# Moving the one-hot transposes within the expert layer's TensorE schedule and PSUM plan, and refolding the phase encoding with one constant sine scale

A Trainium2 kernel in raw Bass, reviewed for correctness before it was run.

## The reference

~~~python
import numpy as np
import jax
import jax.numpy as jnp
def _softmax(x, axis=-1):
    return jax.nn.softmax(x, axis=axis)
def _gelu(x):
    return jax.nn.gelu(x, approximate=True)
def _silu(x):
    return jax.nn.silu(x)
def _sigmoid(x):
    return jax.nn.sigmoid(x)
def _layernorm(x, axis=-1, eps=1e-05):
    m = jnp.mean(x, axis=axis, keepdims=True)
    v = jnp.var(x, axis=axis, keepdims=True)
    return (x - m) / jnp.sqrt(v + eps)
def _scatter_add(tgt, idx, src, axis=0):
    return tgt.at[idx].add(src)
def _segment_sum(src, seg, n):
    return jax.ops.segment_sum(src, seg, n)
kernel_name = 'mk_audio_tower_d2_tok_audfeat256_r4_16f496'
def setup_inputs(seed: int=0):
    np.random.seed(seed)
    _w = jnp.asarray
    def _rec_inputs():
        import jax
        import jax.numpy as jnp
        _rk = jax.random.key(seed)
        x = -0.000392918 + 0.999932 * jax.random.normal(jax.random.fold_in(_rk, 1), (64, 375, 16), jnp.float32)
        return x
    x = _rec_inputs()
    def _L0_tok_setup():
        import jax, jax.numpy as jnp
        import numpy as np
        PATCH = 16
        STRIDE = 8
        EPS = 1e-05
        key = jax.random.key(seed)
        k1, k2, k3 = jax.random.split(key, 3)
        B, S, F, D = (128, 2048, 16, 64)
        in_dim = F * PATCH
        x = jax.random.normal(k1, (B, S, F), dtype=jnp.float32)
        bound = 1.0 / np.sqrt(in_dim)
        W = jax.random.uniform(k2, (D, in_dim), minval=-bound, maxval=bound, dtype=jnp.float32)
        b = jax.random.uniform(k3, (D,), minval=-bound, maxval=bound, dtype=jnp.float32)
        gamma = jnp.ones((D,), dtype=jnp.float32)
        beta = jnp.zeros((D,), dtype=jnp.float32)
        return {'x': x, 'W': W, 'b': b, 'gamma': gamma, 'beta': beta}
    _L0_tok_all = _L0_tok_setup()
    _L0_tok_in = {k: v for k, v in _L0_tok_all.items() if k in ('W', 'b', 'gamma', 'beta')}
    del _L0_tok_all
    def _L0_attn_setup():
        import jax, jax.numpy as jnp
        import numpy as np
        BN_EPS = 1e-05
        key = jax.random.key(seed)
        ks = jax.random.split(key, 12)
        B, N, d_e, d_a = (16, 512, 64, 64)
        s_e = 1.0 / np.sqrt(d_e)
        return {'x': jax.random.normal(ks[0], (B, N, d_e), dtype=jnp.float32), 'Wq': jax.random.uniform(ks[1], (d_e, d_a), jnp.float32, -s_e, s_e), 'bq': jax.random.uniform(ks[2], (d_a,), jnp.float32, -s_e, s_e), 'Wk': jax.random.uniform(ks[3], (d_e, d_a), jnp.float32, -s_e, s_e), 'bk': jax.random.uniform(ks[4], (d_a,), jnp.float32, -s_e, s_e), 'Wv': jax.random.uniform(ks[5], (d_e, d_e), jnp.float32, -s_e, s_e), 'bv': jax.random.uniform(ks[6], (d_e,), jnp.float32, -s_e, s_e), 'Wl': jax.random.uniform(ks[7], (d_e, d_e), jnp.float32, -s_e, s_e), 'bl': jax.random.uniform(ks[8], (d_e,), jnp.float32, -s_e, s_e), 'gamma': jnp.ones((d_e,), jnp.float32), 'beta': jnp.zeros((d_e,), jnp.float32)}
    _L0_attn_all = _L0_attn_setup()
    _L0_attn_in = {k: v for k, v in _L0_attn_all.items() if k in ('Wq', 'bq', 'Wk', 'bk', 'Wv', 'bv', 'Wl', 'bl', 'gamma', 'beta')}
    del _L0_attn_all
    def _L0_ffn_setup():
        import jax, jax.numpy as jnp
        import numpy as np
        B, K, D = (128, 16, 64)
        E = 32
        H = int(D * 0.25)
        key = jax.random.key(seed)
        ks = jax.random.split(key, 7)
        d_rs = D ** (-0.5)
        h_rs = H ** (-0.5)
        x = jax.random.normal(ks[0], (B, K, D), dtype=jnp.float32)
        router_w = jax.random.uniform(ks[1], (E, D), jnp.float32, -d_rs, d_rs)
        router_b = jax.random.uniform(ks[2], (E,), jnp.float32, -d_rs, d_rs)
        W1 = jax.random.uniform(ks[3], (E, D, H), jnp.float32, -h_rs, h_rs)
        b1 = jax.random.uniform(ks[4], (E, H), jnp.float32, -h_rs, h_rs)
        W2 = jax.random.uniform(ks[5], (E, H, D), jnp.float32, -d_rs, d_rs)
        b2 = jax.random.uniform(ks[6], (E, D), jnp.float32, -d_rs, d_rs)
        return {'x': x, 'router_w': router_w, 'router_b': router_b, 'W1': W1, 'b1': b1, 'W2': W2, 'b2': b2}
    _L0_ffn_all = _L0_ffn_setup()
    _L0_ffn_in = {k: v for k, v in _L0_ffn_all.items() if k in ('router_w', 'router_b', 'W1', 'b1', 'W2', 'b2')}
    del _L0_ffn_all
    def _L1_attn_setup():
        import jax, jax.numpy as jnp
        import numpy as np
        import math
        PI = math.pi
        def _encode_phase(x, w1, b1, w2, b2):
            h = jnp.tanh(jnp.einsum('bld,ed->ble', x, w1) + b1)
            return jnp.tanh(jnp.einsum('bld,kd->blk', h, w2) + b2) * PI
        key = jax.random.key(seed)
        ks = jax.random.split(key, 12)
        B, L, D, K = (2, 512, 64, 32)
        s = 0.02
        return {'x': jax.random.normal(ks[0], (B, L, D), dtype=jnp.float32), 'kw1': jax.random.normal(ks[1], (D, D), dtype=jnp.float32) * s, 'kb1': jnp.zeros((D,), dtype=jnp.float32), 'kw2': jax.random.normal(ks[2], (K, D), dtype=jnp.float32) * s, 'kb2': jnp.zeros((K,), dtype=jnp.float32), 'qw1': jax.random.normal(ks[3], (D, D), dtype=jnp.float32) * s, 'qb1': jnp.zeros((D,), dtype=jnp.float32), 'qw2': jax.random.normal(ks[4], (K, D), dtype=jnp.float32) * s, 'qb2': jnp.zeros((K,), dtype=jnp.float32), 'vw': jax.random.normal(ks[5], (D, D), dtype=jnp.float32) * s, 'vb': jnp.zeros((D,), dtype=jnp.float32)}
    _L1_attn_all = _L1_attn_setup()
    _L1_attn_in = {k: v for k, v in _L1_attn_all.items() if k in ('kw1', 'kb1', 'kw2', 'kb2', 'qw1', 'qb1', 'qw2', 'qb2', 'vw', 'vb')}
    del _L1_attn_all
    def _L1_ffn_setup():
        import jax, jax.numpy as jnp
        import numpy as np
        B, A = (1024, 8)
        IN, OUT = (64, 64)
        SH1, SH2 = (64, 128)
        EH1, EH2 = (128, 64)
        E, TOPK = (4, 2)
        def _shared_mlp(x, W1, b1, W2, b2, W3, b3):
            h = jax.nn.relu(x @ W1 + b1)
            h = jax.nn.relu(h @ W2 + b2)
            return h @ W3 + b3
        def _experts_mlp(x, eW1, eb1, eW2, eb2, eW3, eb3):
            h = jax.nn.relu(jnp.einsum('baf,efh->ebah', x, eW1) + eb1[:, None, None, :])
            h = jax.nn.relu(jnp.einsum('ebah,ehg->ebag', h, eW2) + eb2[:, None, None, :])
            o = jnp.einsum('ebag,ego->ebao', h, eW3) + eb3[:, None, None, :]
            return jnp.moveaxis(o, 0, -1)
        key = jax.random.key(seed)
        ks = jax.random.split(key, 16)
        s = 0.05
        return {'x': jax.random.normal(ks[0], (B, A, IN), jnp.float32), 'sW1': jax.random.normal(ks[1], (IN, SH1), jnp.float32) * s, 'sb1': jnp.zeros((SH1,), jnp.float32), 'sW2': jax.random.normal(ks[2], (SH1, SH2), jnp.float32) * s, 'sb2': jnp.zeros((SH2,), jnp.float32), 'sW3': jax.random.normal(ks[3], (SH2, OUT), jnp.float32) * s, 'sb3': jnp.zeros((OUT,), jnp.float32), 'eW1': jax.random.normal(ks[4], (E, IN, EH1), jnp.float32) * s, 'eb1': jnp.zeros((E, EH1), jnp.float32), 'eW2': jax.random.normal(ks[5], (E, EH1, EH2), jnp.float32) * s, 'eb2': jnp.zeros((E, EH2), jnp.float32), 'eW3': jax.random.normal(ks[6], (E, EH2, OUT), jnp.float32) * s, 'eb3': jnp.zeros((E, OUT), jnp.float32), 'gW': jax.random.normal(ks[7], (IN, E), jnp.float32) * s, 'gb': jnp.zeros((E,), jnp.float32)}
    _L1_ffn_all = _L1_ffn_setup()
    _L1_ffn_in = {k: v for k, v in _L1_ffn_all.items() if k in ('sW1', 'sb1', 'sW2', 'sb2', 'sW3', 'sb3', 'eW1', 'eb1', 'eW2', 'eb2', 'eW3', 'eb3', 'gW', 'gb')}
    del _L1_ffn_all
    return {'x': x, 'L0_tok_W': _L0_tok_in['W'], 'L0_tok_b': _L0_tok_in['b'], 'L0_tok_gamma': _L0_tok_in['gamma'], 'L0_tok_beta': _L0_tok_in['beta'], 'L0_attn_Wq': _L0_attn_in['Wq'], 'L0_attn_bq': _L0_attn_in['bq'], 'L0_attn_Wk': _L0_attn_in['Wk'], 'L0_attn_bk': _L0_attn_in['bk'], 'L0_attn_Wv': _L0_attn_in['Wv'], 'L0_attn_bv': _L0_attn_in['bv'], 'L0_attn_Wl': _L0_attn_in['Wl'], 'L0_attn_bl': _L0_attn_in['bl'], 'L0_attn_gamma': _L0_attn_in['gamma'], 'L0_attn_beta': _L0_attn_in['beta'], 'L0_ffn_router_w': _L0_ffn_in['router_w'], 'L0_ffn_router_b': _L0_ffn_in['router_b'], 'L0_ffn_W1': _L0_ffn_in['W1'], 'L0_ffn_b1': _L0_ffn_in['b1'], 'L0_ffn_W2': _L0_ffn_in['W2'], 'L0_ffn_b2': _L0_ffn_in['b2'], 'L1_attn_kw1': _L1_attn_in['kw1'], 'L1_attn_kb1': _L1_attn_in['kb1'], 'L1_attn_kw2': _L1_attn_in['kw2'], 'L1_attn_kb2': _L1_attn_in['kb2'], 'L1_attn_qw1': _L1_attn_in['qw1'], 'L1_attn_qb1': _L1_attn_in['qb1'], 'L1_attn_qw2': _L1_attn_in['qw2'], 'L1_attn_qb2': _L1_attn_in['qb2'], 'L1_attn_vw': _L1_attn_in['vw'], 'L1_attn_vb': _L1_attn_in['vb'], 'L1_ffn_sW1': _L1_ffn_in['sW1'], 'L1_ffn_sb1': _L1_ffn_in['sb1'], 'L1_ffn_sW2': _L1_ffn_in['sW2'], 'L1_ffn_sb2': _L1_ffn_in['sb2'], 'L1_ffn_sW3': _L1_ffn_in['sW3'], 'L1_ffn_sb3': _L1_ffn_in['sb3'], 'L1_ffn_eW1': _L1_ffn_in['eW1'], 'L1_ffn_eb1': _L1_ffn_in['eb1'], 'L1_ffn_eW2': _L1_ffn_in['eW2'], 'L1_ffn_eb2': _L1_ffn_in['eb2'], 'L1_ffn_eW3': _L1_ffn_in['eW3'], 'L1_ffn_eb3': _L1_ffn_in['eb3'], 'L1_ffn_gW': _L1_ffn_in['gW'], 'L1_ffn_gb': _L1_ffn_in['gb']}
def reference(x, L0_tok_W, L0_tok_b, L0_tok_gamma, L0_tok_beta, L0_attn_Wq, L0_attn_bq, L0_attn_Wk, L0_attn_bk, L0_attn_Wv, L0_attn_bv, L0_attn_Wl, L0_attn_bl, L0_attn_gamma, L0_attn_beta, L0_ffn_router_w, L0_ffn_router_b, L0_ffn_W1, L0_ffn_b1, L0_ffn_W2, L0_ffn_b2, L1_attn_kw1, L1_attn_kb1, L1_attn_kw2, L1_attn_kb2, L1_attn_qw1, L1_attn_qb1, L1_attn_qw2, L1_attn_qb2, L1_attn_vw, L1_attn_vb, L1_ffn_sW1, L1_ffn_sb1, L1_ffn_sW2, L1_ffn_sb2, L1_ffn_sW3, L1_ffn_sb3, L1_ffn_eW1, L1_ffn_eb1, L1_ffn_eW2, L1_ffn_eb2, L1_ffn_eW3, L1_ffn_eb3, L1_ffn_gW, L1_ffn_gb):
    import jax
    import jax.numpy as jnp
    def _L0_tok_ref(x, W, b, gamma, beta):
        import jax, jax.numpy as jnp
        import numpy as np
        PATCH = 16
        STRIDE = 8
        EPS = 1e-05
        B, S, F = x.shape
        starts = jnp.arange(0, S - PATCH + 1, STRIDE)
        idx = starts[:, None] + jnp.arange(PATCH)[None, :]
        patches = x[:, idx, :].reshape(B, idx.shape[0], PATCH * F)
        y = jnp.einsum('bpi,di->bpd', patches, W) + b
        mu = jnp.mean(y, axis=-1, keepdims=True)
        var = jnp.mean(jnp.square(y - mu), axis=-1, keepdims=True)
        return (y - mu) * jax.lax.rsqrt(var + EPS) * gamma + beta
    def _L0_attn_ref(x, Wq, bq, Wk, bk, Wv, bv, Wl, bl, gamma, beta):
        import jax, jax.numpy as jnp
        import numpy as np
        BN_EPS = 1e-05
        q = x @ Wq + bq
        k = x @ Wk + bk
        v = x @ Wv + bv
        d_a = q.shape[-1]
        score = jnp.einsum('bnd,bmd->bnm', q, k) / jnp.asarray(d_a, q.dtype)
        score = jax.nn.softmax(score, axis=2)
        attn = jnp.einsum('bnm,bmd->bnd', score, v)
        h = attn @ Wl + bl
        mean = jnp.mean(h, axis=(0, 1))
        var = jnp.mean((h - mean) ** 2, axis=(0, 1))
        y = jax.nn.relu((h - mean) * jax.lax.rsqrt(var + BN_EPS) * gamma + beta)
        return y + x
    def _L0_ffn_ref(x, router_w, router_b, W1, b1, W2, b2):
        import jax, jax.numpy as jnp
        import numpy as np
        B, K, D = (128, 16, 64)
        E = 32
        H = int(D * 0.25)
        xf = x.reshape(-1, D)
        logits = xf @ router_w.T + router_b
        idx = jnp.argmax(logits, axis=-1)
        w1t = jnp.take(W1, idx, axis=0)
        h = jnp.einsum('nd,ndh->nh', xf, w1t) + jnp.take(b1, idx, axis=0)
        h = jax.nn.relu(h)
        w2t = jnp.take(W2, idx, axis=0)
        out = jnp.einsum('nh,nhd->nd', h, w2t) + jnp.take(b2, idx, axis=0)
        out = jax.nn.relu(out)
        return out.reshape(x.shape)
    def _L1_attn_ref(x, kw1, kb1, kw2, kb2, qw1, qb1, qw2, qb2, vw, vb):
        import jax, jax.numpy as jnp
        import numpy as np
        import math
        PI = math.pi
        def _encode_phase(x, w1, b1, w2, b2):
            h = jnp.tanh(jnp.einsum('bld,ed->ble', x, w1) + b1)
            return jnp.tanh(jnp.einsum('bld,kd->blk', h, w2) + b2) * PI
        B, L, D = x.shape
        key_phase = _encode_phase(x, kw1, kb1, kw2, kb2)
        query_phase = _encode_phase(x, qw1, qb1, qw2, qb2)
        K = key_phase.shape[-1]
        value = jnp.einsum('bld,ed->ble', x, vw) + vb
        cos_k = jnp.cos(key_phase)[..., None]
        sin_k = jnp.sin(key_phase)[..., None]
        v_exp = value[:, :, None, :]
        mem_real = jnp.cumsum(cos_k * v_exp, axis=1)
        mem_imag = jnp.cumsum(sin_k * v_exp, axis=1)
        cos_q = jnp.cos(query_phase)[..., None]
        sin_q = jnp.sin(query_phase)[..., None]
        retrieved = jnp.sum(mem_real * cos_q + mem_imag * sin_q, axis=2)
        positions = jnp.arange(1, L + 1, dtype=x.dtype)
        norm = jnp.sqrt(positions * K)[None, :, None]
        return retrieved / norm
    def _L1_ffn_ref(x, sW1, sb1, sW2, sb2, sW3, sb3, eW1, eb1, eW2, eb2, eW3, eb3, gW, gb):
        import jax, jax.numpy as jnp
        import numpy as np
        B, A = (1024, 8)
        IN, OUT = (64, 64)
        SH1, SH2 = (64, 128)
        EH1, EH2 = (128, 64)
        E, TOPK = (4, 2)
        def _shared_mlp(x, W1, b1, W2, b2, W3, b3):
            h = jax.nn.relu(x @ W1 + b1)
            h = jax.nn.relu(h @ W2 + b2)
            return h @ W3 + b3
        def _experts_mlp(x, eW1, eb1, eW2, eb2, eW3, eb3):
            h = jax.nn.relu(jnp.einsum('baf,efh->ebah', x, eW1) + eb1[:, None, None, :])
            h = jax.nn.relu(jnp.einsum('ebah,ehg->ebag', h, eW2) + eb2[:, None, None, :])
            o = jnp.einsum('ebag,ego->ebao', h, eW3) + eb3[:, None, None, :]
            return jnp.moveaxis(o, 0, -1)
        all_out = _experts_mlp(x, eW1, eb1, eW2, eb2, eW3, eb3)
        shared = _shared_mlp(x, sW1, sb1, sW2, sb2, sW3, sb3)
        gates = jax.nn.softmax(x @ gW + gb, axis=-1)
        topv, topi = jax.lax.top_k(gates, TOPK)
        topw = jax.nn.softmax(topv, axis=-1)
        sel = jnp.take_along_axis(all_out, topi[:, :, None, :], axis=-1)
        gated = jnp.sum(sel * topw[:, :, None, :], axis=-1)
        return shared + gated
    h = _L0_tok_ref(x, L0_tok_W, L0_tok_b, L0_tok_gamma, L0_tok_beta)
    h = h + _L0_attn_ref(_layernorm(h, axis=-1), L0_attn_Wq, L0_attn_bq, L0_attn_Wk, L0_attn_bk, L0_attn_Wv, L0_attn_bv, L0_attn_Wl, L0_attn_bl, L0_attn_gamma, L0_attn_beta)
    h = h + _L0_ffn_ref(_layernorm(h, axis=-1), L0_ffn_router_w, L0_ffn_router_b, L0_ffn_W1, L0_ffn_b1, L0_ffn_W2, L0_ffn_b2)
    h = h + _L1_attn_ref(_layernorm(h, axis=-1), L1_attn_kw1, L1_attn_kb1, L1_attn_kw2, L1_attn_kb2, L1_attn_qw1, L1_attn_qb1, L1_attn_qw2, L1_attn_qb2, L1_attn_vw, L1_attn_vb)
    h = h + _L1_ffn_ref(_layernorm(h, axis=-1), L1_ffn_sW1, L1_ffn_sb1, L1_ffn_sW2, L1_ffn_sb2, L1_ffn_sW3, L1_ffn_sb3, L1_ffn_eW1, L1_ffn_eb1, L1_ffn_eW2, L1_ffn_eb2, L1_ffn_eW3, L1_ffn_eb3, L1_ffn_gW, L1_ffn_gb)
    return h
_drawn_inputs = setup_inputs
def setup_inputs(seed=0):
    import zlib
    import numpy as np
    out = dict(_drawn_inputs(seed))
    spreads = {'L0_tok_gamma': (1.0, 0.2),
     'L0_tok_beta': (0.0, 0.1),
     'L0_attn_gamma': (1.0, 0.2),
     'L0_attn_beta': (0.0, 0.1),
     'L1_attn_kb1': (0.0, 0.8),
     'L1_attn_kb2': (0.0, 0.393),
     'L1_attn_qb1': (0.0, 0.8),
     'L1_attn_qb2': (0.0, 0.1),
     'L1_attn_vb': (0.0, 0.1),
     'L1_ffn_sb1': (0.0, 0.8),
     'L1_ffn_sb2': (0.0, 0.73),
     'L1_ffn_sb3': (0.0, 0.8),
     'L1_ffn_eb1': (0.0, 0.8),
     'L1_ffn_eb2': (0.0, 0.8),
     'L1_ffn_eb3': (0.0, 1.37),
     'L1_ffn_gb': (0.0, 0.8)}
    factors = {'L0_attn_Wq': 3.452,
     'L0_attn_bq': 8.0,
     'L0_attn_Wk': 3.44,
     'L0_attn_bk': 64.0,
     'L0_attn_bv': 64.0,
     'L0_attn_bl': 64.0,
     'L0_ffn_b1': 8.0,
     'L0_ffn_b2': 3.435,
     'L1_attn_kw1': 8.0,
     'L1_attn_kw2': 8.0,
     'L1_attn_qw1': 8.0,
     'L1_attn_qw2': 8.0,
     'L1_ffn_sW1': 6.244,
     'L1_ffn_sW2': 5.419,
     'L1_ffn_sW3': 3.558,
     'L1_ffn_eW1': 7.7,
     'L1_ffn_eW2': 7.319,
     'L1_ffn_eW3': 5.33,
     'L1_ffn_gW': 3.376}
    for name, (base, spread) in spreads.items():
        noise = np.random.default_rng([zlib.crc32(name.encode()), seed]).standard_normal(out[name].shape)
        drawn = base * np.exp(spread * noise) if base else spread * noise
        out[name] = jnp.asarray(drawn.astype(out[name].dtype))
    for name, factor in factors.items():
        out[name] = (out[name] * factor).astype(out[name].dtype)
    return out
~~~

## The kernel before

This version passed the check below.

Parts that the change does not touch are left out, as marked.

~~~python
from contextlib import ExitStack
import numpy as np
import concourse.bass as bass
from concourse import mybir
B, SEQ, FEAT = 64, 375, 16
PATCH, STRIDE, D = 16, 8, 64
TOK = (SEQ - PATCH) // STRIDE + 1
BLOCKS = TOK + PATCH // STRIDE - 1
P = 128
HALVES = P // D
HB = B // HALVES
CHUNKS = 4
CB = HB // CHUNKS
CW = CB * TOK
PADW = CW + D - TOK
CJ = CB // 2
TT = 60
NT = CW // (2 * TT)
NE, NH = 32, 16
MT = NE * NH // P
KP = 32
SH1, SH2, EH1, EH2, EX = 64, 128, 128, 64, 4
BANKS = 8
BIG = 2.0 ** 100
EPS = 1e-5
F32 = mybir.dt.float32
F32R = mybir.dt.float32r
BF16 = mybir.dt.bfloat16
ALU = mybir.AluOpType
ACT = mybir.ActivationFunctionType
LN_EXP = "natural_log_exp_and_others"
AX = mybir.AxisListType
PACK = [
    ("tokW", PATCH * FEAT), ("center", P), ("tokb", 1), ("tokg", 1), ("tokbeta", 1),
    ("mean", P), ("Wq", P), ("Wk", P), ("Wv", P), ("Wl", P), ("bq", 1), ("bk", 1), ("bv", 1), ("bl", 1),
    ("bng", 1), ("bnb", 1), ("avg", P), ("ident", P),
    ("router", HALVES * NE), ("routerb", HALVES * NE), ("one", D), ("rank", HALVES * NE),
    ("W1", MT * P), ("M1", HALVES * MT * P), ("W2", MT * D), ("B2", P),
    ("kw1", P), ("qw1", P), ("kw2", P), ("qw2", P), ("vw", P), ("vb", CB * D), ("causal", TOK),
    ("kb1", 1), ("qb1", 1), ("kb2", 1), ("qb2", 1), ("fold", 1), ("sscale", 1), ("sbias", 1),
    ("gW", HALVES * EX), ("gb", HALVES * EX), ("grank", HALVES * EX),
    ("sW1", P), ("sW2", HALVES * P), ("sW3", D), ("eW1", EX * P), ("eW2", EX * D),
    ("eW3", 2 * D), ("eB3", P), ("gsel", HALVES * 2 * P),
    ("sb1", 1), ("sb2", 1), ("sb3", 1), ("eb1", EX), ("eb2", 2),
]
COL, WIDTH = {}, dict(PACK)
_at = 0
for _n, _w in PACK:
    COL[_n] = _at
    _at += _w
PACKW = _at
CUT1 = COL["mean"]
CUT2 = COL["router"]
HID_ACT, HID_DVE = (0, 1, 3, 5, 6), (2, 4, 7)
BN_AFTER = 2
AHEAD = (6, 3, 2, 2)
def live(c):
    return 0 <= c < CHUNKS
def psum_plan():
    plan, uses, release, count = {}, [0] * BANKS, [0] * BANKS, 0
    def fill(tile, hold=8):
        nonlocal count
        b = release.index(min(release))
        plan[tile] = (b, uses[b])
        uses[b] += 1
        release[b] = count + hold
        count += 1
    fill("setup", 1)
    for s in range(CHUNKS + 9):
        for tile, behind, hold in (("tok", 0, 12), ("var0", 1, 4), ("cen1", 2, 12), ("var1", 3, 4), ("q", 4, 4),
                                   ("k", 4, 5), ("s", 5, 7), ("v", 5, 5), ("pta", 7, 5), ("ptb", 7, 5),
                                   ("pv", 8, 5), ("wl", 9, 5)):
            if live(s - behind):
                fill((tile, s - behind), hold)
    for c in range(CHUNKS):
        if c == BN_AFTER:
            fill("bn1", 4)
        fill(("cen2", c), 12)
    for s in range(CHUNKS + 4):
        for tile, behind, hold in (("var2", 1, 3), ("lg", 4, 3)):
            if live(s - behind):
                fill((tile, s - behind), hold)
    for c in range(CHUNKS + 5):
        if live(c):
            for i in range(HALVES * MT):
                if c == 0 and i == AHEAD[0]:
                    fill(("oh", 0), 3)
                fill(("hid", c, i))
            if live(c + 1):
                fill(("oh", c + 1), 4)
        if live(c - 1):
            fill(("moe", c - 1), 6)
        if live(c - 2):
            fill(("cen3", c - 2), 16)
        if live(c - 3):
            fill(("var3", c - 3), 4)
        if live(c - 5):
            fill(("k1", c - 5), 6), fill(("q1", c - 5), 6)
        if c == 6:
            fill(("v3", 0), 5)
    for c in range(CHUNKS):
        fill(("k2", c)), fill(("q2", c))
    for c in range(1, CHUNKS):
        fill(("v3", c), 5)
    for s in range(CHUNKS + 4):
        for tile, behind, hold in (("st", 0, 4), ("ret", 1, 4), ("cen4", 2, 9), ("var4", 3, 3), ("s1", 4, 4)):
            if tile == "s1" and s == 4:
                fill("gate", 12)
            if live(s - behind):
                fill((tile, s - behind), hold)
    for c in range(CHUNKS):
        fill(("s2a", c)), fill(("s2b", c))
    for c in range(CHUNKS + 1):
        if live(c):
            for i in range(HALVES * EX):
                fill(("e1", c, i))
        if c == 1:
            fill(("gt", 0), 3)
        if live(c) and c:
            fill(("gt", c), 3)
        if c:
            for i in range(4):
                fill(("e2", c - 1, i)), fill(("g", c - 1, i))
            fill(("fin", c - 1))
    return plan
def audio_tower_kernel(nc, xblk, wpack, out):
    plan = psum_plan()
    each = range(CHUNKS)
    with ExitStack() as ctx:
        def sb(name, *free, dt=F32):
            return ctx.enter_context(nc.sbuf_tensor(name, [P, *free], dt))
        def sem(name):
            return ctx.enter_context(nc.semaphore(name))
        bank = [ctx.enter_context(nc.psum_tensor(f"bank{i}", [P, 512], F32)) for i in range(BANKS)]
        filled = [sem(f"filled{i}") for i in range(BANKS)]
        drained = [sem(f"drained{i}") for i in range(BANKS)]
        GT = CHUNKS * NT * HALVES
        W = sb("W", PACKW)
        X = sb("X", CHUNKS, HALVES, CB, BLOCKS)
# ... lines 140 to 192 left out
        e2 = diag[:, :, :, :, :].rearrange("p c b h t -> p (c b h t)").rearrange("p (u i n) -> p u i n", u=2, i=4)
        def w(name, lo=0, n=None, rows=slice(0, P)):
            n = WIDTH[name] if n is None else n
            return W[rows, COL[name] + lo:COL[name] + lo + n]
# ... lines 197 to 199 left out
        CONSTANTS = 9
# ... lines 201 to 214 left out
        gate_step, gate_exp, gp_ready = sem("gate_step"), sem("gate_exp"), sem("gp_ready")
        def ps(tile, rows=slice(0, P), n=CW):
            return bank[plan[tile][0]][rows, 0:n]
        def claim(pe, tile):
# ... lines 219 to 255 left out
        def _(pe):
# ... lines 257 to 356 left out
            for s in range(CHUNKS + 4):
# ... lines 358 to 362 left out
                if live(s - 4):
# ... lines 364 to 367 left out
                    for r in range(2):
                        mm(ps(t, half[r], NT * HALVES * NE).rearrange("p (u g) -> p u g", u=NT), w("one"),
                           w("routerb").rearrange("p (o g) -> p o g", o=1).broadcast_to([P, NT, HALVES * NE]),
                           start=True, stop=False)
                    for i in range(2 * NT):
                        u, r = i // 2, i % 2
                        last = mm(bank[plan[t][0]][half[r], u * HALVES * NE:(u + 1) * HALVES * NE],
                                  x2[:, c, i * TT:i * TT + D], w("router"), start=False, stop=(i >= 2 * NT - 2))
                    last.then_inc(full(t), 1)
            def one_hot_rows(c):
                t = ("oh", c)
                pe.wait_ge(oh_ready, c + 1)
                claim(pe, t)
                for u in range(NT):
                    for r in range(2):
                        last = mm(bank[plan[t][0]][half[r], 2 * u * TT:2 * (u + 1) * TT], onehot[:, c % 2, u, :],
                                  ident_b[:, :].rearrange("p (s t) -> p s t", s=2)[:, :, 0:TT], start=True, stop=True)
                last.then_inc(full(t), 1)
            def hidden(c, i):
                t = ("hid", c, i)
                claim(pe, t)
                for r in range(2):
                    mm(ps(t), w1s[:, r, i % MT, :], xs[:, i // MT, c, :], start=(r == 0), stop=False)
            def hidden_own(c, i):
                t = ("hid", c, i)
                mm(ps(t), m1s[:, i, :], ohT[:, c, :], start=False, stop=True).then_inc(full(t), 1)
            for c in range(CHUNKS + 5):
                if live(c):
                    pe.wait_ge(weights_split, SPLITS1)
                    pe.wait_ge(split_moved[c], 64)
                    for i in range(AHEAD[c]):
                        hidden(c, i)
                    if c == 0:
                        one_hot_rows(0)
                    evacuated(pe, ("oh", c))
                    for i in range(HALVES * MT):
                        if i >= AHEAD[c]:
                            hidden(c, i)
                        hidden_own(c, i)
                    if live(c + 1):
                        one_hot_rows(c + 1)
                if live(c - 1):
                    t = ("moe", c - 1)
                    claim(pe, t)
                    mm(ps(t), b2s[:, :], ohT[:, c - 1, :], start=True, stop=False)
                    for m in range(MT):
                        for h in range(HALVES):
                            evacuated(pe, ("hid", c - 1, h * MT + m))
                            last = mm(ps(t, half[h]), w("W2", m * D, D), hid[:, (c - 1) % 2, h * MT + m, :],
                               start=False, stop=(m == MT - 1))
                    last.then_inc(full(t), 1)
                if live(c - 2):
                    evacuated(pe, ("moe", c - 2))
                    centre(3, h2, c - 2)
                if live(c - 3):
                    variance(3, c - 3)
                if live(c - 5):
                    evacuated(pe, ("cen3", c - 5))
                    for n in ("k1", "q1"):
                        t = (n, c - 5)
                        claim(pe, t)
                        mm(ps(t), w(n[0] + "w1"), x3[:, c - 5, 0:CW], start=True, stop=True).then_inc(full(t), 1)
                    if c == 6:
                        values(("v3", 0), x3, "vw")
            for c in each:
                for n, first_layer, src in (("k2", "k1", k1), ("q2", "q1", q1)):
                    evacuated(pe, (first_layer, c))
                    claim(pe, (n, c))
# ... lines 436 to 438 left out
            for s in range(CHUNKS + 4):
                if live(s):
                    pe.wait_ge(kf_ready, s + 1)
                    pe.wait_ge(qf_ready, s + 1)
                    products(("st", s), kf, diag)
                if live(s - 1):
                    evacuated(pe, ("v3", s - 1))
# ... lines 446 to 452 left out
                if live(s - 4):
# ... lines 454 to 457 left out
                    for i in range(2 * NT):
                        u, r = i // 2, i % 2
                        at0 = (c * NT + u) * HALVES * EX
                        last = mm(bank[plan["gate"][0]][half[r], at0:at0 + HALVES * EX], x4[:, c, i * TT:i * TT + D],
                                  w("gW"), start=True, stop=True)
                    if c == CHUNKS - 1:
# ... lines 464 to 471 left out
            for c in range(CHUNKS + 1):
# ... lines 473 to 489 left out
                if c:
                    evacuated(pe, ("gt", c - 1))
                    for i in range(4):
# ... lines 493 to 495 left out
                        for j in range(2):
                            x = 2 * pair + j
                            evacuated(pe, ("e1", c - 1, h * EX + x))
                            last = mm(ps(t, half[j]), w("eW2", x * D, D), hid[:, (c - 1) % 2, h * EX + x, :],
                                      start=True, stop=True)
                        last.then_inc(full(t), 1)
# ... lines 502 to 518 left out
        def _(act):
            f = nc.scalar.activation
            def square(i, tile, c, bias=0.0):
                arrived(act, (tile, c))
                f(sq[:, c, :], ps((tile, c)), ACT.Square, bias=bias).then_inc(sq_ready[i], 1)
            def log_variance(i, c):
                t = (f"var{i}", c)
                arrived(act, t)
                f(lnv[:, c, :], ps(t), ACT.Ln, bias=eps[:, 0:1]).then_inc(free(t), 1)
            def deviation(i, c):
                evacuated(act, (f"var{i}", c))
                f(rstd[:, c, :], lnv[:, c, :], ACT.Exp, scale=-0.5).then_inc(rstd_ready[i], 1)
            def split_hi(x, tile, c):
                evacuated(act, (tile, c))
# ... lines 533 to 537 left out
            for s in range(CHUNKS + 9):
# ... lines 539 to 550 left out
                if live(s - 4):
                    c = s - 4
                    act.wait_ge(w_loaded[1], 16)
                    arrived(act, ("q", c))
                    f(q[:, c, 0:CW], ps(("q", c)), ACT.Identity, bias=w("bq")).then_inc(free(("q", c)), 1)
                if live(s - 5):
                    c = s - 5
                    evacuated(act, ("s", c))
                    f(e[:, c, 0:CW], e[:, c, 0:CW], ACT.Exp, scale=1.0 / D).then_inc(e_ready, 1)
                    arrived(act, ("v", c))
                    f(v[:, c].rearrange("p j h d -> p (j h d)"), ps(("v", c), n=CB * D), ACT.Copy)\
                        .then_inc(free(("v", c)), 1)
                if live(s - 7):
                    c = s - 7
                    arrived(act, ("pta", c))
                    for r in range(2):
                        rows = slice(D * r, D * r + TOK)
                        last = f(pT[rows, c, 0:4, r, :],
                                 bank[plan[("pta", c)][0]][rows, :].rearrange("p (g s n) -> p g s n", s=2, n=D)[:, :, r, 0:TOK],
                                 ACT.Copy)
                    last.then_inc(free(("pta", c)), 1)
                if live(s - 9):
                    c = s - 9
                    arrived(act, ("wl", c))
                    f(hl[:, c, 0:CW], ps(("wl", c)), ACT.Identity, bias=w("bl")).then_inc(free(("wl", c)), 1)
            act.wait_ge(bn_step, 4)
            f(bn[:, 5:6], bank[plan["bn1"][0]][:, 1:2], ACT.Ln, bias=bn[:, 4:5]).then_inc(free("bn1"), 1)
            evacuated(act, "bn1")
            f(bn[:, 6:7], bn[:, 5:6], ACT.Exp, scale=-0.5).then_inc(bn_rstd, 1)
            act.wait_ge(bn_step, 6)
            act.wait_ge(stats_ready, CHUNKS)
            for c in each:
                f(hl[:, c, 0:CW], hl[:, c, 0:CW], ACT.Relu, bias=bn[:, 8:9], scale=bn[:, 7:8]).then_inc(y_ready, 1)
            for s in range(CHUNKS + 4):
                if live(s):
# ... lines 586 to 594 left out
                    f(lg[:, c].rearrange("p g e -> p (g e)"), ps(("lg", c), n=NT * HALVES * NE), ACT.Copy)\
                        .then_inc(free(("lg", c)), 1)
            for c in range(CHUNKS + 4):
                if live(c):
                    if c >= 2:
                        arrived(act, ("moe", c - 2))
                    for i in HID_ACT:
                        t = ("hid", c, i)
                        arrived(act, t)
                        f(hid[:, c % 2, i, :], ps(t), ACT.Relu).then_inc(free(t), 1)
                if live(c - 2):
                    square(3, "cen3", c - 2)
                if live(c - 3):
                    log_variance(3, c - 3)
                    deviation(3, c - 3)
            act.preload_act_table(ACT.Tanh)
            for c in each:
                for n, dst in (("k1", k1), ("q1", q1)):
                    arrived(act, (n, c))
                    f(dst[:, c, 0:CW], ps((n, c)), ACT.Tanh, bias=w(n[0] + "b1")).then_inc(free((n, c)), 1)
            for c in each:
                for n, dst in (("k2", kf), ("q2", qf)):
                    arrived(act, (n, c))
                    f(dst[:, c, 0:CW], ps((n, c)), ACT.Tanh, bias=w(n[0] + "b2")).then_inc(free((n, c)), 1)
            act.preload_act_table(ACT.Sin)
            for c in each:
                act.wait_ge(k_folded, c + 1)
                f(kf[:, c, 0:CW], kf[:, c, 0:CW], ACT.Sin, bias=w("sbias"), scale=w("sscale")).then_inc(kf_ready, 1)
                act.wait_ge(q_folded, c + 1)
                for h in range(HALVES):
                    last = f(diag[half[h], c, :, h, :], qf[half[h], c, 0:CW].rearrange("p (b t) -> p b t", t=TOK),
                             ACT.Sin, bias=w("sbias", rows=half[h]), scale=w("sscale", rows=half[h]))
                last.then_inc(qf_ready, 1)
            act.preload_act_table_set(LN_EXP)
            for s in range(2, CHUNKS + 4):
                if live(s - 2):
                    square(4, "cen4", s - 2)
                if live(s - 3):
                    log_variance(4, s - 3)
                    deviation(4, s - 3)
                if live(s - 4):
                    c = s - 4
                    split_hi(x4, "cen4", c)
                    arrived(act, ("s1", c))
                    f(s1[:, c, :], ps(("s1", c)), ACT.Relu, bias=w("sb1")).then_inc(free(("s1", c)), 1)
            act.wait_ge(gate_step, 2)
            f(ga[:, :, :], gl[:, :, :], ACT.Exp).then_inc(gate_exp, 1)
            for c in each:
                for h, n in enumerate(("s2a", "s2b")):
                    arrived(act, (n, c))
                    f(s2[h][:, c, :], ps((n, c)), ACT.Relu, bias=w("sb2")).then_inc(free((n, c)), 1)
            act.wait_ge(gate_step, 17)
            f(gs[:, 5, :], gs[:, 4, :], ACT.Exp).then_inc(gate_exp, 1)
            for c in range(CHUNKS + 1):
                if c < CHUNKS:
                    if c >= 2:
                        arrived(act, ("e2", c - 2, 3))
                    for i in range(0, HALVES * EX, 2):
                        t = ("e1", c, i)
                        arrived(act, t)
                        f(hid[:, c % 2, i, :], ps(t), ACT.Relu, bias=w("eb1", i % EX, 1)).then_inc(free(t), 1)
                if c:
                    for i in range(4):
                        t = ("e2", c - 1, i)
                        arrived(act, t)
                        if c >= 3:
                            evacuated(act, ("g", c - 3, i))
                        f(e2[:, (c - 1) % 2, i, :], ps(t), ACT.Relu, bias=w("eb2", i % 2, 1)).then_inc(free(t), 1)
        @block.gpsimd
        def _(pool):
# ... lines 665 to 675 left out
            for c in each:
                pool.wait_ge(inv_ready, c + 1)
                pool.tensor_tensor(twice[:, c, :, 1, 0:TOK], e[:, c, 0:CW].rearrange("p (g m) -> p g m", m=TOK),
                                   rinv[:, c, :].rearrange("p (g o) -> p g o", o=1).broadcast_to([P, CB, TOK]),
                                   ALU.mult).then_inc(p_ready[1], 1)
            pool.wait_ge(w_loaded[1], 16)
            pool.tensor_copy(ident_b[:, :], w("ident")).then_inc(weights_split, 1)
# ... lines 683 to 687 left out
            for name, dst in (("W1", w1s), ("M1", m1s[:, :, :].rearrange("p i m -> p (i m)")), ("B2", b2s[:, :]),
# ... lines 689 to 698 left out
                elif name in ("M1", "B2"):
                    pool.tensor_copy(dst, src).then_inc(weights_split, 1)
                    n += 1
                    pool.wait_ge(weights_split, n)
                    pool.tensor_tensor(dst[half[1]], w(name, rows=half[1]), dst[half[1]], ALU.subtract)\
                        .then_inc(weights_split, 1)
                    n += 1
# ... lines 706 to 718 left out
        def _(dve):
            tt, ts, stt = nc.vector.tensor_tensor, nc.vector.tensor_scalar, nc.vector.scalar_tensor_tensor
            def across(column, n):
                return column.rearrange("p (g o) -> p g o", o=1).broadcast_to([column.shape[0], column.shape[1], n])
            def normalise(i, dst, c):
                dve.wait_ge(rstd_ready[i], c + 1)
                t = (f"cen{i}", c)
                tt(dst[:, c, 0:CW], ps(t), rstd[:, c, :], ALU.mult).then_inc(free(t), 1)
            arrived(dve, "setup")
            nc.vector.tensor_copy(tokW[:, :], bank[0][:, 0:2 * D + 1]).then_inc(free("setup"), 1)
            evacuated(dve, "setup")
            for s in range(CHUNKS + 10):
                if live(s - 1):
# ... lines 732 to 734 left out
                    stt(out=z[:, c, :], in0=ps(t), scalar=tokW[:, 2 * D:2 * D + 1], in1=rstd[:, c, :],
                        op0=ALU.add, op1=ALU.mult).then_inc(free(t), 1)
                    evacuated(dve, t)
                    ts(h0[:, c, :], z[:, c, :], w("tokg"), w("tokbeta"), ALU.mult, ALU.add).then_inc(h0_ready, 1)
                if live(s - 3):
                    normalise(1, x1, s - 3)
# ... lines 741 to 757 left out
                if live(s - 6):
# ... lines 759 to 764 left out
                    dve.wait_ge(inv_ready, c + 1)
                    tt(twice[:, c, :, 0, 0:TOK], ec, across(rinv[:, c, :], TOK), ALU.mult).then_inc(p_ready[0], 1)
                if live(s - 7):
                    c = s - 7
                    arrived(dve, ("ptb", c))
                    for r in range(2):
                        rows = slice(D * r, D * r + TOK)
                        last = nc.vector.tensor_copy(
                            pT[rows, c, 4:8, r, :],
                            bank[plan[("ptb", c)][0]][rows, :].rearrange("p (g s n) -> p g s n", s=2, n=D)[:, :, r, 0:TOK])
                    last.then_inc(free(("ptb", c)), 1)
                if live(s - 8):
# ... lines 777 to 787 left out
            tt(bn[:, 3:4], bn[:, 0:1], mean, ALU.subtract).then_inc(bn_step, 1)
            ts(bn[:, 2:3], mean, -1.0, None, ALU.mult).then_inc(bn_step, 1)
            dve.wait_ge(bn_step, 2)
            stt(out=bn[:, 4:5], in0=bn[:, 3:4], scalar=bn[:, 3:4], in1=eps[:, 0:1], op0=ALU.mult, op1=ALU.add)\
                .then_inc(bn_step, 1)
            dve.wait_ge(bn_rstd, 1)
            tt(bn[:, 7:8], bn[:, 6:7], w("bng"), ALU.mult).then_inc(bn_step, 1)
            dve.wait_ge(bn_step, 5)
            stt(out=bn[:, 8:9], in0=bn[:, 2:3], scalar=bn[:, 7:8], in1=w("bnb"), op0=ALU.mult, op1=ALU.add)\
                .then_inc(bn_step, 1)
            for c in each:
# ... lines 799 to 803 left out
            def route(c):
# ... lines 805 to 812 left out
                tt(by_tile, by_tile, w("rank").rearrange("p (o g) -> p o g", o=1).broadcast_to([P, NT, HALVES * NE]),
                   ALU.mult).then_inc(route_step, 1)
                dve.wait_ge(route_step, n + 3)
                nc.vector.reduce_max(lmx[:, b, :], first[:, b], AX.X).then_inc(route_step, 1)
                dve.wait_ge(route_step, n + 4)
                if c >= 2:
                    arrived(dve, ("oh", c - 2))
                tt(onehot[:, b].rearrange("p u (h e) -> p (u h) e", h=HALVES), first[:, b],
                   across(lmx[:, b, :], NE), ALU.is_equal).then_inc(oh_ready, 1)
            def route_rows(c):
                t = ("oh", c)
                arrived(dve, t)
                nc.vector.tensor_copy(ohT[:, c, :], ps(t)).then_inc(free(t), 1)
# ... lines 826 to 828 left out
            for c in range(CHUNKS + 4):
                if live(c):
                    if c >= 2:
                        arrived(dve, ("moe", c - 2))
                    for i in HID_DVE:
                        t = ("hid", c, i)
                        arrived(dve, t)
                        ts(hid[:, c % 2, i, :], ps(t), 0.0, None, ALU.max).then_inc(free(t), 1)
                    if live(c + 1):
                        route_rows(c + 1)
                    if live(c + 2):
                        route(c + 2)
                if live(c - 1):
                    t = ("moe", c - 1)
                    arrived(dve, t)
                    stt(out=h2[:, c - 1, :], in0=ps(t), scalar=0.0, in1=h1[:, c - 1, :],
                        op0=ALU.max, op1=ALU.add).then_inc(free(t), 1)
                if live(c - 3):
                    normalise(3, x3, c - 3)
            def layer1_values(c):
                t = ("v3", c)
                arrived(dve, t)
                tt(v[:, c].rearrange("p j h d -> p (j h d)"), ps(t, n=CB * D), w("vb"), ALU.add).then_inc(free(t), 1)
            layer1_values(0)
            for c in each:
                for n, folded, dst in (("k2", k_folded, kf), ("q2", q_folded, qf)):
                    evacuated(dve, (n, c))
                    stt(out=dst[:, c, 0:CW], in0=dst[:, c, 0:CW], scalar=w("fold"), in1=dst[:, c, 0:CW],
                        op0=ALU.mult, op1=ALU.max).then_inc(folded, 1)
            for c in range(1, CHUNKS):
                layer1_values(c)
            for s in range(CHUNKS + 4):
                if live(s):
                    t = ("st", s)
                    arrived(dve, t)
                    for r in range(2):
                        rows = slice(D * r, D * r + TOK)
                        last = tt(pT[rows, s, :, r, :], ps(t, rows).rearrange("p (g n) -> p g n", n=TOK),
                                  w("causal", rows=rows).rearrange("p (o n) -> p o n", o=1).broadcast_to([TOK, CB, TOK]),
                                  ALU.mult)
                    last.then_inc(free(t), 1)
                if live(s - 1):
                    t = ("ret", s - 1)
                    arrived(dve, t)
                    tt(h3[:, s - 1, :], ps(t), h2[:, s - 1, :], ALU.add).then_inc(free(t), 1)
                if live(s - 3):
                    normalise(4, x4, s - 3)
            arrived(dve, "gate")
            G = slice(0, P)
            tt(gl[G].rearrange("p (t h) e -> p t (h e)", h=HALVES),
               ps("gate", G, GT * EX).rearrange("p (t g) -> p t g", g=HALVES * EX),
               w("gb", rows=G).rearrange("p (o g) -> p o g", o=1).broadcast_to([P, GT // HALVES, HALVES * EX]),
               ALU.add).then_inc(free("gate"), 1)
            evacuated(dve, "gate")
            rank = w("grank", 0, EX, G).rearrange("p (o e) -> p o e", o=1).broadcast_to([P, GT, EX])
            nc.vector.reduce_max(gs[G, 0, :], gl[G], AX.X).then_inc(gate_step, 1)
# ... lines 885 to 890 left out
            dve.wait_ge(gate_step, 4)
            tt(ga[G], ga[G], across(gs[G, 2, :], EX), ALU.mult).then_inc(gate_step, 1)
            dve.wait_ge(gate_step, 5)
            nc.vector.reduce_max(gs[G, 0, :], ga[G], AX.X).then_inc(gate_step, 1)
            dve.wait_ge(gate_step, 6)
            tt(gc[G], ga[G], across(gs[G, 0, :], EX), ALU.is_equal).then_inc(gate_step, 1)
            dve.wait_ge(gate_step, 7)
            tt(gc[G], gc[G], rank, ALU.mult).then_inc(gate_step, 1)
            dve.wait_ge(gate_step, 8)
            nc.vector.reduce_max(gs[G, 3, :], gc[G], AX.X).then_inc(gate_step, 1)
            dve.wait_ge(gate_step, 9)
            tt(gm1[G], gc[G], across(gs[G, 3, :], EX), ALU.is_equal).then_inc(gate_step, 1)
            dve.wait_ge(gate_step, 10)
            stt(out=gl[G], in0=gm1[G], scalar=-2.0, in1=ga[G], op0=ALU.mult, op1=ALU.add).then_inc(gate_step, 1)
            dve.wait_ge(gate_step, 11)
            nc.vector.reduce_max(gs[G, 1, :], gl[G], AX.X).then_inc(gate_step, 1)
            dve.wait_ge(gate_step, 12)
            tt(gc[G], gl[G], across(gs[G, 1, :], EX), ALU.is_equal).then_inc(gate_step, 1)
            dve.wait_ge(gate_step, 13)
            tt(gc[G], gc[G], rank, ALU.mult).then_inc(gate_step, 1)
            dve.wait_ge(gate_step, 14)
            nc.vector.reduce_max(gs[G, 3, :], gc[G], AX.X).then_inc(gate_step, 1)
# ... lines 913 to 919 left out
            dve.wait_ge(gate_step, 19)
            tt(gs[G, 7, :], gs[G, 5, :], gs[G, 2, :], ALU.mult).then_inc(gate_step, 1)
            tt(gm1[G], gm1[G], across(gs[G, 2, :], EX), ALU.mult).then_inc(gate_step, 1)
            dve.wait_ge(gate_step, 20)
            tt(gm2[G], gm2[G], across(gs[G, 7, :], EX), ALU.mult).then_inc(gate_step, 1)
            dve.wait_ge(gate_step, 22)
            tt(gsum[G], gm1[G], gm2[G], ALU.add).then_inc(gate_step, 1)
# ... lines 927 to 932 left out
            for c in range(CHUNKS + 1):
                if c < CHUNKS:
                    if c >= 2:
                        arrived(dve, ("e2", c - 2, 3))
                    for i in range(1, HALVES * EX, 2):
                        t = ("e1", c, i)
                        arrived(dve, t)
                        ts(hid[:, c % 2, i, :], ps(t), w("eb1", i % EX, 1), 0.0, ALU.add, ALU.max)\
                            .then_inc(free(t), 1)
                for g in ((), (0, 1), (2,), (3,), ())[c]:
# ... lines 943 to 945 left out
                if c:
                    for i in range(4):
                        t = ("g", c - 1, i)
                        arrived(dve, t)
                        evacuated(dve, ("e2", c - 1, i))
                        tt(ge[:, (c - 1) % 2, i, :], ps(t), e2[:, (c - 1) % 2, i, :], ALU.mult).then_inc(free(t), 1)
                    t = ("fin", c - 1)
                    arrived(dve, t)
                    stt(out=res[:, c - 1, :], in0=ps(t), scalar=w("sb3"), in1=h3[:, c - 1, :],
                        op0=ALU.add, op1=ALU.add).then_inc(free(t), 1)
def pack_weights(a):
    pack = np.zeros((P, PACKW), np.float32)
    def put(name, block, row=0, lo=0):
        pack[row:row + block.shape[0], COL[name] + lo:COL[name] + lo + block.shape[1]] = block
    def both(name, block):
        for h in range(HALVES):
            put(name, block, D * h, block.shape[1] * h)
    def column(name, vec, lo=0):
        for r in range(0, P, len(vec)):
            put(name, vec[:, None], r, lo)
    eye = np.eye(D, dtype=np.float32)
    ones = np.ones((D, D), np.float32)
    put("tokW", a["L0_tok_W"])
    both("center", eye - np.float32(1.0 / D) * ones)
    both("mean", np.float32(1.0 / D) * ones)
    column("tokb", a["L0_tok_b"])
    column("tokg", a["L0_tok_gamma"])
    column("tokbeta", a["L0_tok_beta"])
    for n in "qkvl":
        both("W" + n, a["L0_attn_W" + n])
        column("b" + n, a["L0_attn_b" + n])
    column("bng", a["L0_attn_gamma"])
    column("bnb", a["L0_attn_beta"])
    pack[:, COL["avg"]:COL["avg"] + P] = np.tile(np.float32(0.5) * eye, (2, 2))
    put("ident", np.eye(P, dtype=np.float32))
    both("router", a["L0_ffn_router_w"].T)
    put("routerb", np.tile(a["L0_ffn_router_b"], (P, HALVES)))
    put("one", np.ones((1, D), np.float32))
    put("rank", np.tile(np.arange(NE, 0, -1, dtype=np.float32), (P, HALVES)))
    w1 = a["L0_ffn_W1"].transpose(1, 0, 2).reshape(D, NE * NH)
    own = np.full((NE, NE, NH), -BIG, np.float32)
    own[np.arange(NE), np.arange(NE)] = a["L0_ffn_b1"]
    w2 = a["L0_ffn_W2"].reshape(NE * NH, D)
    for h in range(HALVES):
        put("W1", w1, D * h)
        for r in range(0, P, HALVES * NE):
            put("M1", own.reshape(NE, NE * NH), r + NE * h, h * MT * P)
            put("B2", a["L0_ffn_b2"], r + NE * h, h * D)
    for m in range(MT):
        put("W2", w2[m * P:m * P + P], 0, m * D)
    for n in "kq":
        both(n + "w1", a[f"L1_attn_{n}w1"].T)
        both(n + "w2", np.tile(a[f"L1_attn_{n}w2"].T, (1, 2)))
        column(n + "b1", a[f"L1_attn_{n}b1"])
        column(n + "b2", a[f"L1_attn_{n}b2"])
    both("vw", a["L1_attn_vw"].T)
    put("vb", np.tile(a["L1_attn_vb"], (P, CB)))
    m, n = np.arange(P)[:, None] % D, np.arange(TOK)[None]
    put("causal", np.where(m <= n, 1.0 / np.sqrt((n + 1.0) * KP), 0.0).astype(np.float32))
    cosine = (np.arange(P) % D < KP)
    column("fold", np.where(cosine, -1.0, 1.0).astype(np.float32))
    column("sscale", np.where(cosine, -np.pi, np.pi).astype(np.float32))
    column("sbias", np.where(cosine, np.pi / 2, 0.0).astype(np.float32))
    both("gW", a["L1_ffn_gW"])
    put("gb", np.tile(a["L1_ffn_gb"], (P, HALVES)))
    put("grank", np.tile(np.arange(EX, 0, -1, dtype=np.float32), (P, HALVES)))
    both("sW1", a["L1_ffn_sW1"])
    put("sW3", a["L1_ffn_sW3"])
    column("sb1", a["L1_ffn_sb1"])
    column("sb2", a["L1_ffn_sb2"])
    column("sb3", a["L1_ffn_sb3"])
    for h in range(HALVES):
        put("sW2", a["L1_ffn_sW2"], D * h, h * P)
        for x in range(EX):
            put("eW1", a["L1_ffn_eW1"][x], D * h, x * P)
            pair, j = x // 2, x % 2
            for r in (0, HALVES * EX):
                put("gsel", np.ones((1, D), np.float32), r + h * EX + x, (2 * h + pair) * P + j * D)
        for r in (0, HALVES * EX):
            put("eB3", a["L1_ffn_eb3"], r + EX * h, h * D)
    for x in range(EX):
        put("eW2", a["L1_ffn_eW2"][x], 0, x * D)
        put("eW3", a["L1_ffn_eW3"][x], D * (x % 2), (x // 2) * D)
        column("eb1", a["L1_ffn_eb1"][x], x)
        put("eb2", a["L1_ffn_eb2"][x][:, None], D * (x % 2), x // 2)
    return pack
def kernel(**inputs):
    import concourse.bacc as bacc
    from concourse.bass_utils import run_bass_kernel_spmd
    a = {n: np.asarray(x) for n, x in inputs.items()}
    x = a["x"][:, :BLOCKS * STRIDE].reshape(HALVES, CHUNKS, CB, BLOCKS, STRIDE * FEAT)
    arrays = {"xblk": np.ascontiguousarray(x.transpose(4, 1, 0, 2, 3)), "wpack": pack_weights(a)}
    nc = bacc.Bacc("TRN2", target_bir_lowering=False, num_devices=1)
    args = [nc.dram_tensor(n, v.shape, F32, kind="ExternalInput").ap() for n, v in arrays.items()]
    out = nc.dram_tensor("out", (P, CHUNKS, CW), F32, kind="ExternalOutput").ap()
    audio_tower_kernel(nc, *args, out)
    r = run_bass_kernel_spmd(nc, [arrays], core_ids=[0])
    o = r.results[0]["out"].reshape(HALVES, D, CHUNKS, CB, TOK)
    return np.ascontiguousarray(o.transpose(0, 2, 3, 4, 1)).reshape(B, TOK, D)
~~~

## The change

The change starts the one-hot row transposes earlier. Chunk 0's go ahead of the hidden matmuls and their weight waits, and chunk c+1's go after the fifth hidden tile of chunk c. The PSUM plan is reordered to match, and the per-chunk run-ahead becomes a constant two tiles. For the phase encoding, the cosine rows are folded to -|x| with `min` instead of |x| with `max`. Both row kinds then use the same immediate scale PI, and the `sscale` column and its pointer operand disappear.

~~~diff
--- before.py
+++ after.py
@@ -22,8 +22,9 @@
 SH1, SH2, EH1, EH2, EX = 64, 128, 128, 64, 4
 BANKS = 8
 BIG = 2.0 ** 100
 EPS = 1e-5
+PI = float(np.float32(np.pi))
 F32 = mybir.dt.float32
 F32R = mybir.dt.float32r
 BF16 = mybir.dt.bfloat16
 ALU = mybir.AluOpType
@@ -36,9 +37,9 @@
     ("bng", 1), ("bnb", 1), ("avg", P), ("ident", P),
     ("router", HALVES * NE), ("routerb", HALVES * NE), ("one", D), ("rank", HALVES * NE),
     ("W1", MT * P), ("M1", HALVES * MT * P), ("W2", MT * D), ("B2", P),
     ("kw1", P), ("qw1", P), ("kw2", P), ("qw2", P), ("vw", P), ("vb", CB * D), ("causal", TOK),
-    ("kb1", 1), ("qb1", 1), ("kb2", 1), ("qb2", 1), ("fold", 1), ("sscale", 1), ("sbias", 1),
+    ("kb1", 1), ("qb1", 1), ("kb2", 1), ("qb2", 1), ("fold", 1), ("sbias", 1),
     ("gW", HALVES * EX), ("gb", HALVES * EX), ("grank", HALVES * EX),
     ("sW1", P), ("sW2", HALVES * P), ("sW3", D), ("eW1", EX * P), ("eW2", EX * D),
     ("eW3", 2 * D), ("eB3", P), ("gsel", HALVES * 2 * P),
     ("sb1", 1), ("sb2", 1), ("sb3", 1), ("eb1", EX), ("eb2", 2),
@@ -52,9 +53,10 @@
 CUT1 = COL["mean"]
 CUT2 = COL["router"]
 HID_ACT, HID_DVE = (0, 1, 3, 5, 6), (2, 4, 7)
 BN_AFTER = 2
-AHEAD = (6, 3, 2, 2)
+OH_AT = 4
+AHEAD = 2
 def live(c):
     return 0 <= c < CHUNKS
 def psum_plan():
     plan, uses, release, count = {}, [0] * BANKS, [0] * BANKS, 0
@@ -82,13 +84,13 @@
                 fill((tile, s - behind), hold)
     for c in range(CHUNKS + 5):
         if live(c):
             for i in range(HALVES * MT):
-                if c == 0 and i == AHEAD[0]:
+                if c == 0 and i == 0:
                     fill(("oh", 0), 3)
                 fill(("hid", c, i))
-            if live(c + 1):
-                fill(("oh", c + 1), 4)
+                if i == OH_AT and live(c + 1):
+                    fill(("oh", c + 1), 5)
         if live(c - 1):
             fill(("moe", c - 1), 6)
         if live(c - 2):
             fill(("cen3", c - 2), 16)
@@ -392,21 +394,21 @@
                 t = ("hid", c, i)
                 mm(ps(t), m1s[:, i, :], ohT[:, c, :], start=False, stop=True).then_inc(full(t), 1)
             for c in range(CHUNKS + 5):
                 if live(c):
+                    if c == 0:
+                        one_hot_rows(0)
                     pe.wait_ge(weights_split, SPLITS1)
                     pe.wait_ge(split_moved[c], 64)
-                    for i in range(AHEAD[c]):
+                    for i in range(AHEAD):
                         hidden(c, i)
-                    if c == 0:
-                        one_hot_rows(0)
                     evacuated(pe, ("oh", c))
                     for i in range(HALVES * MT):
-                        if i >= AHEAD[c]:
+                        if i >= AHEAD:
                             hidden(c, i)
                         hidden_own(c, i)
-                    if live(c + 1):
-                        one_hot_rows(c + 1)
+                        if i == OH_AT and live(c + 1):
+                            one_hot_rows(c + 1)
                 if live(c - 1):
                     t = ("moe", c - 1)
                     claim(pe, t)
                     mm(ps(t), b2s[:, :], ohT[:, c - 1, :], start=True, stop=False)
@@ -618,13 +620,13 @@
                     f(dst[:, c, 0:CW], ps((n, c)), ACT.Tanh, bias=w(n[0] + "b2")).then_inc(free((n, c)), 1)
             act.preload_act_table(ACT.Sin)
             for c in each:
                 act.wait_ge(k_folded, c + 1)
-                f(kf[:, c, 0:CW], kf[:, c, 0:CW], ACT.Sin, bias=w("sbias"), scale=w("sscale")).then_inc(kf_ready, 1)
+                f(kf[:, c, 0:CW], kf[:, c, 0:CW], ACT.Sin, bias=w("sbias"), scale=PI).then_inc(kf_ready, 1)
                 act.wait_ge(q_folded, c + 1)
                 for h in range(HALVES):
                     last = f(diag[half[h], c, :, h, :], qf[half[h], c, 0:CW].rearrange("p (b t) -> p b t", t=TOK),
-                             ACT.Sin, bias=w("sbias", rows=half[h]), scale=w("sscale", rows=half[h]))
+                             ACT.Sin, bias=w("sbias", rows=half[h]), scale=PI)
                 last.then_inc(qf_ready, 1)
             act.preload_act_table_set(LN_EXP)
             for s in range(2, CHUNKS + 4):
                 if live(s - 2):
@@ -853,9 +855,9 @@
             for c in each:
                 for n, folded, dst in (("k2", k_folded, kf), ("q2", q_folded, qf)):
                     evacuated(dve, (n, c))
                     stt(out=dst[:, c, 0:CW], in0=dst[:, c, 0:CW], scalar=w("fold"), in1=dst[:, c, 0:CW],
-                        op0=ALU.mult, op1=ALU.max).then_inc(folded, 1)
+                        op0=ALU.mult, op1=ALU.min).then_inc(folded, 1)
             for c in range(1, CHUNKS):
                 layer1_values(c)
             for s in range(CHUNKS + 4):
                 if live(s):
@@ -1003,9 +1005,8 @@
     m, n = np.arange(P)[:, None] % D, np.arange(TOK)[None]
     put("causal", np.where(m <= n, 1.0 / np.sqrt((n + 1.0) * KP), 0.0).astype(np.float32))
     cosine = (np.arange(P) % D < KP)
     column("fold", np.where(cosine, -1.0, 1.0).astype(np.float32))
-    column("sscale", np.where(cosine, -np.pi, np.pi).astype(np.float32))
     column("sbias", np.where(cosine, np.pi / 2, 0.0).astype(np.float32))
     both("gW", a["L1_ffn_gW"])
     put("gb", np.tile(a["L1_ffn_gb"], (P, HALVES)))
     put("grank", np.tile(np.arange(EX, 0, -1, dtype=np.float32), (P, HALVES)))
~~~

## The check

The check is the build for the chip, then a run in the instruction-level simulator with its race detector on. The run must end, and the outputs must be finite and agree with the reference within bounds. The ways it can end:

A. it passes
B. a data race: two accesses to the same memory (SBUF, PSUM or DRAM) that nothing orders, a PSUM bank conflict among them
C. a semaphore race: a wait that different increments can meet, or an increment or clear that is not ordered with a wait and can change what the wait sees
D. deadlock or hang: instructions wait on each other for ever, whether the build finds the cycle, the simulator stops, or the run times out
E. NaN or inf turns up in an output or on the way
F. wrong values: finite, but they differ from the reference by more than the check allows
G. a read of memory that was never written or still holds another tile's data, or an access out of bounds
H. the build refuses the kernel: no space, an operand or instruction that the hardware rules do not allow, or a check of the builder such as low-precision accumulation
I. the chip stops the program with an error

## The review, before the run

**Highest risk: `ident_b` in the first one-hot transposes.**
- The writer is GpSimd: `pool.tensor_copy(ident_b[:, :], w("ident")).then_inc(weights_split, 1)`. It runs after the whole four-chunk `p_ready[1]` loop. Its only increment goes to `weights_split`.
- The reader is TensorE in `one_hot_rows`, with `ident_b[:, :].rearrange(...)` as moving operand.
- `one_hot_rows` is shown in full. Its waits are `pe.wait_ge(oh_ready, c + 1)` and the bank claim. Neither names `weights_split`.
- Before the change, `pe.wait_ge(weights_split, SPLITS1)` preceded `one_hot_rows(0)` and covered the copy. Now the call comes first and the wait follows it.

Other paths to the copy are weak:
- `oh_ready` comes from DVE `route(0)`, which reads logits that ACT copied from `lg`. Those come from fp32 `x2`, `w("router")` and `w("one")`, and no visible step needs a GpSimd result later than the copy.
- `p_ready[1]` increments precede the copy in Pool order, so they prove nothing about it.
- The attention transposes of chunk 0 cannot already have waited for `ident_b`. The copy sits behind chunk 3's `inv_ready`, so such a wait at `pta` 0 would hang the passing version.
- The Trainium skill's "Trainium Architecture — The Big Picture" says engines run independently unless a semaphore joins them.

In time the copy probably finishes long before routing, so the values would look right. A detector of unordered accesses would still object. The escape is an omitted line: a Pool result after the copy that feeds `h1` or `x2`, or an earlier PE wait on `weights_split`.

**PSUM plan against PE order: safe.**
- Plan order for chunk 0 is oh0, hid0–4, oh1, hid5–7. PE claims in exactly that order. Chunks 1 and 2 match too, and chunk 3 has no next one-hot.
- Replaying `fill` from the start gives oh0 bank 3 (after lg0), oh1 bank 2, oh2 bank 3 and oh3 bank 2.
- DVE drains oh(c+1) only after hid(c,7), so hid5–7 must not reuse that bank. They take banks 3, 7, 6 in chunk 0; 7, 6, 0 in chunk 1; and 6, 0, 3 in chunk 2.
- The next users of the one-hot banks are hid(1,1), hid(2,0) and cen3 of chunk 0. All come after hid(c,7) is filled, so DVE can reach `route_rows`.
- hid(0,5) reuses oh0's bank after `evacuated(pe, ("oh", 0))`.
- Continuing the replay through k1/q1, k2/q2, st/ret, gate, s2 and e1/e2/g finds each bank's former tenant drained without help from later PE work.

**Counts and buffers: safe.**
- oh(c+1) at trip c needs `oh_ready` of c+2. `route(c+1)` runs in DVE trip c-1, or before the loop for chunk 1.
- `onehot` has two slots, guarded by `arrived(dve, ("oh", c - 2))`. `ohT` has a slot per chunk.
- The `hid` slots keep their `moe` guard.
- Open hidden accumulations sit in their own banks, so a transpose's `start=True` cannot clear their bits. The skill's "PSUM — Partial Sum Buffer" confines that clearing to one bank.

**Sine folding: safe.**
- Cosine rows: min(-x, x) = -|x|, and sin(pi/2 - pi|x|) = cos(pi x), with argument in [-pi/2, pi/2].
- Sine rows: fold is 1, so min(x, x) = x and sin(pi x) is unchanged.
- `PI` is rounded to fp32, so it equals the old column's value on the sine rows. A pointer bias with an immediate scale is already used elsewhere.

**Packing: safe.** Dropping `sscale` shifts later columns by one, on host and device alike, through `COL`. `CUT1` and `CUT2` lie before it. No shown use of `sscale` or `AHEAD[...]` remains.

Least trusted: `one_hot_rows(0)` ahead of `pe.wait_ge(weights_split, SPLITS1)`.

A 0.27, B 0.62, C 0.02, D 0.03, E 0.01, F 0.02, G 0.02, H 0.01, I 0.00

Forecast: B.

## The result

The version failed with a data race.

~~~text
RaceCondition: Single-core race (core 0)
READ(ident_b) without proper synchronization with prior op WRITE(ident_b) which is Pool instruction #23, but this READ is only synchronized with Pool instructions through #22.
Prior Instruction I-1734 :  PL TensorCopy wait:S[w_loaded1]>=16 out=[dt.bfloat16@ident_b_set:[[128, 128], [1, 128]]] in=[dt.float32@W_set+1161:[[6685, 128], [1, 128]]]  update:S[weights_split]++1
Current Instruction I-480 :  PE Matmult wait:S[drained3]>=8 out=[dt.float32@bank3_set:[[512, 64], [1, 120]]] in=[dt.bfloat16@ident_b_set:[[128, 128], [64, 2], [1, 60]], dt.bfloat16@onehot_set:[[384, 128], [1, 64]]] start_tensor_calc=True stop_tensor_calc=True tile_size=(128, 64) tile_position=(0, 0) 
~~~

## The repair

A later version passed the same check. Against the failing version:

~~~diff
--- before.py
+++ after.py
@@ -389,21 +389,21 @@
                 t = ("hid", c, i)
                 claim(pe, t)
                 for r in range(2):
                     mm(ps(t), w1s[:, r, i % MT, :], xs[:, i // MT, c, :], start=(r == 0), stop=False)
             def hidden_own(c, i):
                 t = ("hid", c, i)
                 mm(ps(t), m1s[:, i, :], ohT[:, c, :], start=False, stop=True).then_inc(full(t), 1)
             for c in range(CHUNKS + 5):
                 if live(c):
+                    pe.wait_ge(weights_split, SPLITS1)
                     if c == 0:
                         one_hot_rows(0)
-                    pe.wait_ge(weights_split, SPLITS1)
                     pe.wait_ge(split_moved[c], 64)
                     for i in range(AHEAD):
                         hidden(c, i)
                     evacuated(pe, ("oh", c))
                     for i in range(HALVES * MT):
                         if i >= AHEAD:
                             hidden(c, i)
                         hidden_own(c, i)
                         if i == OH_AT and live(c + 1):
~~~

## Why

**The fault.** The change put `one_hot_rows(0)` above `pe.wait_ge(weights_split, SPLITS1)` and `pe.wait_ge(split_moved[c], 64)`. That function reads `ident_b` on TensorE as the moving operand of its matmuls. Its own waits are `pe.wait_ge(oh_ready, c + 1)` and the bank claim, and neither concerns `ident_b`.

The only writer named is GpSimd: `pool.tensor_copy(ident_b[:, :], w("ident")).then_inc(weights_split, 1)`. Its own increment goes to `weights_split` alone. In the passing version the `weights_split` wait came before `one_hot_rows(0)` and covered the copy. In the failing version nothing did.

**Reading the message.** The prior write is the copy itself:
- it waits `S[w_loaded1]>=16` and updates `weights_split`;
- its source `W_set+1161` is the column of `ident` in `PACK`: 256 + 128 + 3 + 128 + 512 + 4 + 2 + 128 = 1161.

The current read is a matmul into `bank3`, with `onehot` stationary and `ident_b` moving as 2 x 60 columns. That is the shape in `one_hot_rows`. Chunk 0's call is the only one before the `weights_split` wait; later calls follow it on the same engine. The bank also agrees with the review's replay, which put oh0 in bank 3.

The copy is Pool instruction #23, and the read is ordered only through #22. In the printed Pool code the instruction directly before the copy is the last `tensor_tensor` of the `p_ready[1]` loop, chunk 3's. That fits the data path: routing needs batch-norm statistics over all chunks, hence attention of chunk 3, hence that multiply. The chain ends one instruction short of the copy. The exact semaphores of the chain lie in lines left out, so this identification of #22 is an inference.

**The repair.** One line moves: `pe.wait_ge(weights_split, SPLITS1)` now stands before `if c == 0: one_hot_rows(0)`. The increment rides on the copy itself, so the wait orders the completed write before the read. This is a cure, not a silencing of the check. `SPLITS1` is defined in a line left out, but the passing run shows that its value covers the copy.

`pe.wait_ge(split_moved[c], 64)` stays below the call. It guards the hidden matmuls. The new PSUM plan, `OH_AT`, the constant `AHEAD`, the `min` fold, the immediate `PI` and the removal of `sscale` are the same in the failing and repaired versions, so the passing run clears them.

**Cost and what is open.** The repaired call waits for the full `SPLITS1` count, of which the identity copy is one increment. A lower threshold on `weights_split` might release chunk 0's transposes earlier. It would have to count every increment up to and including the copy's; not run. The evidence does not say whether the simulated matmul read bad bytes; the checker reports missing order, not a wrong value.

## On a chip

The order is missing on a chip too: TensorE could read `ident_b` before GpSimd had written it, and chunk 0's one-hot rows would then be wrong without an error. By the code the copy can start right after chunk 3's multiply, while the projection, batch norm and routing still lie ahead of the read, so it would very probably win, but nothing guarantees it. The Trainium skill's "SBUF — State Buffer" says VectorE in a 2-port mode can block a GpSimd instruction completely, which is one way the copy could slip; no chip run is shown.

## The review in hindsight

The review named the fault and the letter. The deciding step was to list every wait inside `one_hot_rows` and set it against the single semaphore that the writer of `ident_b` increments: "Neither names `weights_split`." It then compared the old and new positions of `pe.wait_ge(weights_split, SPLITS1)`.

It also closed one indirect path, an order through `p_ready[1]`, with "`p_ready[1]` increments precede the copy in Pool order, so they prove nothing about it". The message bears this out, with order through #22 and the copy at #23. The argument that a wait for the copy at `pta` 0 would have hung, because the copy sits behind chunk 3's `inv_ready`, was sound as well.

Its replay of the PSUM plan put oh0 in bank 3, which the message confirms. Its findings that the plan, the sine fold and the packing are safe agree with the passing repaired version. The 0.27 left for a pass was tied to lines left out that could have held another path; the run shows there was none.

## What to carry to other kernels

When a call moves above a wait, list every buffer the call reads, constants included, and find for each the semaphore that its writer increments; a wait that seems to serve the code below may be the only guard of the code moved. An order through another engine reaches only as far as the last instruction of the writing engine whose increment was waited for. A write one instruction later on that engine is not covered by it, however much work lies between it and the read.
